# A change to a kernel

A Trainium2 kernel in raw Bass. Each change is traced through the code before it is run; then its result is given, and at the end why.

## The inputs

From the reference program:

~~~python
kernel_name = 'mk_vit_tower_d2_tok_img256_r4_d0c51f'
~~~

The reference program's inputs, by name, type and shape:

~~~text
x: float32 [64, 64, 64, 3]
L0_tok_fc0_w: float32 [3, 64]
L0_tok_fc0_b: float32 [64]
L0_tok_w1r: float32 [4, 64, 64, 16, 16]
L0_tok_w1i: float32 [4, 64, 64, 16, 16]
L0_tok_w2r: float32 [4, 64, 64, 16, 16]
L0_tok_w2i: float32 [4, 64, 64, 16, 16]
L0_tok_pw_w: float32 [4, 64, 64]
L0_tok_pw_b: float32 [4, 64]
L0_tok_gamma: float32 [4, 64]
L0_tok_beta: float32 [4, 64]
L0_tok_fc1_w: float32 [64, 128]
L0_tok_fc1_b: float32 [128]
L0_tok_fc2_w: float32 [128, 1]
L0_tok_fc2_b: float32 [1]
L0_attn_t: float32 [4]
L0_attn_w_qkv: float32 [64, 384]
L0_attn_mem_kv: float32 [2, 4, 32, 4]
L0_attn_w_out: float32 [128, 64]
L0_attn_b_out: float32 [64]
L0_attn_g_out: float32 [64]
L0_attn_g_pre: float32 [64]
L0_ffn_Wg: float32 [8, 64]
L0_ffn_bg: float32 [8]
L0_ffn_W1: float32 [8, 256, 64]
L0_ffn_b1: float32 [8, 256]
L0_ffn_W2: float32 [8, 64, 256]
L0_ffn_b2: float32 [8, 64]
L1_attn_Wq: float32 [64, 64]
L1_attn_bq: float32 [64]
L1_attn_Wk: float32 [64, 64]
L1_attn_bk: float32 [64]
L1_attn_Wv: float32 [64, 64]
L1_attn_bv: float32 [64]
L1_attn_Wo: float32 [64, 64]
L1_attn_bo: float32 [64]
L1_ffn_gate_w: float32 [64, 16]
L1_ffn_gate_b: float32 [16]
L1_ffn_w1: float32 [16, 64, 128]
L1_ffn_b1: float32 [16, 128]
L1_ffn_w2: float32 [16, 128, 64]
L1_ffn_b2: float32 [16, 64]
L1_ffn_gamma: float32 [64]
L1_ffn_beta: float32 [64]
~~~

## The kernel

This version passes the check below. Parts that the changes do not touch are left out, as marked.

~~~python
from contextlib import ExitStack
import numpy as np
import concourse.bass as bass
from concourse import mybir
F32 = mybir.dt.float32
F16 = mybir.dt.float16
ACT = mybir.ActivationFunctionType
ALU = mybir.AluOpType
AX = mybir.AxisListType
P = 128
C = 64
S = 64
# ... lines 13 to 19 left out
Q = 4
GI = 2 * Q
BK = 512
EPS = 1e-5
ENGINES = 5
def dft_constants():
# ... lines 26 to 35 left out
    g0 = np.stack([np.kron(np.eye(2), np.cos(h_ang)), np.kron(np.eye(2), -np.sin(h_ang))], 1)
    cs, sn = np.cos(w_ang), np.sin(w_ang)
    part = np.stack([np.stack([cs, -sn], 1), np.stack([sn, cs], 1)], 0)
# ... lines 39 to 50 left out
def tower_layout(x, fc0_w, fc0_b, w1r, w1i, w2r, w2i, pw_w):
    x, fc0_w, fc0_b, pw_w, w1r, w1i, w2r, w2i = (
        np.asarray(t) for t in (x, fc0_w, fc0_b, pw_w, w1r, w1i, w2r, w2i))
    B = x.shape[0]
# ... lines 55 to 72 left out
def build(nc, d, B, out):
# ... lines 74 to 76 left out
    with ExitStack() as ctx:
        def sem(name):
            return ctx.enter_context(nc.semaphore(name))
# ... lines 80 to 84 left out
        ident = sb("ident", [P, P])
# ... lines 86 to 107 left out
        def at(off, *shape, parts=P):
            n = int(np.prod(shape))
            assert off + n <= ARENA, (off, shape)
            v = arena[0:parts, off:off + n]
            if len(shape) == 2:
                v = v.rearrange("p (a b) -> p a b", a=shape[0])
            if len(shape) == 3:
                v = v.rearrange("p (a b c) -> p a b c", a=shape[0], b=shape[1])
            if len(shape) == 4:
                v = v.rearrange("p (a b c e) -> p a b c e", a=shape[0], b=shape[1], c=shape[2])
            return v
        banks = ctx.enter_context(nc.psum_tensor("bank", [P, 8, BK], F32))
        bank = [banks[:, i, :] for i in range(8)]
        phase_done = sem("phase_done")
        zeroed = sem("zeroed")
        waited = {e.engine: sem(f"waited_{n}") for n, e in (
# ... lines 124 to 140 left out
        g0 = at(1024 + B * K1 + M2 * P + 384, P)
        spec0 = [at(8192 + u * NCH * MB * MC, NCH, MB, 2, K1) for u in range(2)]
        assert 1024 + B * K1 + M2 * P + 512 <= 8192
        def sync_spectrum0(sp):
# ... lines 145 to 153 left out
            for u in range(2):
                half_p = slice(u * C, (u + 1) * C)
# ... lines 156 to 168 left out
        def tensor_spectrum0(pe):
# ... lines 170 to 174 left out
            with pe.Fori(0, NP // 2) as i:
                for u in range(2):
# ... lines 177 to 184 left out
                    for k in range(4):
                        part, wh = k // 2, k % 2
# ... lines 187 to 197 left out
        def vector_spectrum0(dve):
# ... lines 199 to 203 left out
            for u in range(2):
                half_p = slice(u * C, (u + 1) * C)
# ... lines 206 to 214 left out
            with dve.Fori(0, NB // 2 if NB > 1 else 1) as t:
                for u in range(2 if NB > 1 else 1):
                    for k in range(M2):
# ... lines 218 to 220 left out
                        dve.tensor_copy(spec0[u][:, k // 2, :, k % 2, :],
                                        bank[4 + k % 4][:].rearrange("p (b k) -> p b k", b=MB)).then_inc(fc0_copied, 1)
# ... lines 223 to 248 left out
        def sync_mix(sp, l, first):
            def load(c):
                u = c % 3
                if c > 2:
                    sp.wait_ge(mix_done, (l * NCH + c) * 2 - 4)
                sp.dma_start(s_sb[u][:, 0], spec_in[c]).then_inc(s_loaded[u], 16)
                sp.dma_start(w_sb[u], d["w_modes"][l, c]).then_inc(w_loaded[u], 16)
            def store(c):
                for v in range(2):
                    sp.wait_ge(mixed_turned, (l * NCH + c) * 8 + (4 * v + 12))
                    sp.dma_start(spec_out[2 * c + v], m_sb[c % 2][v].rearrange("p b o -> p (b o)")).then_inc(mixed_stored[c % 2], 16)
            for c in range(3):
                load(c)
            for u in range(2):
                half_p = slice(u * C, (u + 1) * C)
                for dst, name in ((gamma, "gamma"), (beta, "beta")):
                    sp.dma_start(dst[half_p, :], d[name][l].rearrange("(c a) -> c a", a=1)).then_inc(layer_loaded, 16)
                if not first:
                    sp.dma_start(wst[half_p, :], d["pw_t"][l]).then_inc(layer_loaded, 16)
                    sp.dma_start(pwb[half_p, :], d["pw_b"][l].rearrange("(c a) -> c a", a=1)).then_inc(layer_loaded, 16)
# ... lines 269 to 273 left out
            sp.sem_inc(waited[sp.engine], 1)
            for u in range(2):
                sp.wait_ge(mixed_stored[u], l * (NCH * 16) + (NCH * 16 + 32))
            sp.sem_inc(waited[sp.engine], 1)
        def tensor_mix(pe, l, first):
            for c in range(NCH):
# ... lines 280 to 284 left out
                for v in range(2):
                    pe.wait_ge(mixed_turned, n * 8 + (4 * v + 4))
                    pe.sem_inc(waited[pe.engine], 1)
# ... lines 288 to 294 left out
        def scalar_mix(act, l, first):
# ... lines 296 to 298 left out
            for c in range(NCH):
                u = c % 3
                act.wait_ge(s_loaded[u], third(l, c))
                act.activation(s_sb[u][0:C, 1], s_sb[u][C:P, 0], ACT.Copy).then_inc(imag_up, 1)
        def vector_mix(dve, l, first):
            if first:
                dve.sem_inc(mixed_turned, 8)
            def rotate(c):
                u = c % 3
                dve.wait_ge(s_loaded[u], third(l, c))
                dve.sem_inc(waited[dve.engine], 1)
                dve.tensor_copy(s_sb[u][C:P, 1], s_sb[u][0:C, 0]).then_inc(real_down, 1)
                dve.wait_ge(imag_up, l * NCH + (c + 1))
                dve.tensor_scalar(s_sb[u][C:P, 0], s_sb[u][C:P, 0], -1.0, None, ALU.mult).then_inc(imag_negated, 1)
# ... lines 313 to 347 left out
        def sync_inverse(sp, l, first):
# ... lines 349 to 354 left out
            def load_group(g, i):
# ... lines 356 to 358 left out
                sp.dma_start(grp[g % 2][:, k2].rearrange("p m b o -> p m (b o)"),
                             spec_out[k2, :, g * (GI * HB):(g + 1) * (GI * HB)].rearrange("m p x -> p m x")).then_inc(grp_loaded[g % 2], 16)
# ... lines 361 to 382 left out
        def fill_basis(eng, u):
            for par in range(2):
                eng.tensor_copy(hin[u][par][FREQ[par]].rearrange("p (h r x) -> p h r x", h=2, r=RP),
                                hpx(fb2[FREQ[par], :]).unsqueeze(2).to_broadcast([C, 2, RP, S])).then_inc(filled[u], 1)
        def gpsimd_inverse(pool, l, first):
            for par in range(2):
                pool.tensor_copy(a2[1][par][CHAN[par]], wst[CHAN[par], :].unsqueeze(2).to_broadcast([C, C, RP])).then_inc(filled[1], 1)
        def tensor_inverse(pe, l, first):
            if first:
                pe.sem_inc(y_done, 8)
            def rows(p):
# ... lines 394 to 397 left out
                pe.sem_inc(waited[pe.engine], 1)
                for r in range(2):
                    for v in range(2):
                        for par in range(2):
                            k_p = slice(v * C, (v + 1) * C)
                            mm = pe.matmul(bank[2 * v + r][FREQ[par], :], ga[k_p, r * S:(r + 1) * S],
                                           grp[p // Q % 2][k_p, :, par * Q + q, :], start=True, stop=True,
                                           tile_position=(v * C, (1 - par) * C))
# ... lines 406 to 409 left out
            def columns(p, T):
# ... lines 411 to 420 left out
                pe.sem_inc(waited[pe.engine], 1)
# ... lines 422 to 436 left out
            pe.matmul(bank[0][:, 0:1], half[:], bn[:, 0:1], start=True, stop=True).then_inc(bn_sum, 1)
            pe.wait_ge(bn_step, l * BN_STEPS + 4)
            pe.matmul(bank[1][:, 0:1], half[:], bn[:, 4:5], start=True, stop=True).then_inc(bn_sum, 1)
        BN_STEPS = 8
        def scalar_inverse(act, l, first):
# ... lines 442 to 444 left out
            def gelu(s):
# ... lines 446 to 449 left out
                if par == 0:
                    act.wait_ge(in_loaded[v], l * (NP * 16) + (p * 16 + 16))
                    act.sem_inc(waited[act.engine], 1)
# ... lines 453 to 466 left out
            for par in range(2):
                act.activation(a2[0][par][CHAN[par]], wst[CHAN[par], :].unsqueeze(2).to_broadcast([C, C, RP]),
                               ACT.Copy).then_inc(filled[0], 1)
# ... lines 470 to 478 left out
            act.sem_inc(waited[act.engine], 1)
            act.activation(bn[:, 6:7], bn[:, 5:6], ACT.Sqrt).then_inc(bn_root, 1)
        def vector_inverse(dve, l, first):
# ... lines 482 to 484 left out
            def turn(p, i):
                n = l * NP + p
                v, half_c, par = i // 4, i // 2 % 2, i % 2
                if i == 0:
                    dve.wait_ge(rows_done, n + 1)
                    dve.wait_ge(y_done, n * 4 + 4)
                c0 = half_c * 16
                dve.transpose(a2[p % 2][par][FREQ[par], v * 32 + c0:v * 32 + c0 + 16, :],
                              banks[FREQ[par], 2 * v:2 * v + 2, :].rearrange("p r (k c) -> p c r k", k=M2)[:, c0:c0 + 16]
                              ).then_inc(rows_turned, 1)
            def moments(p, t):
# ... lines 496 to 498 left out
                dve.bn_stats(stats[:, p * 48 + 6 * t:p * 48 + 6 * t + 6],
                             by_half(yout[p % 2])[:, T // 2, h, T % 2 * BK:T % 2 * BK + BK]).then_inc(y_seen, 1)
# ... lines 501 to 514 left out
            base = l * BN_STEPS
            dve.wait_ge(y_seen, (l + 1) * (NP * 8) + 16)
            dve.sem_inc(waited[dve.engine], 1)
            dve.bn_aggr(bn[:, 0:2], stats[:]).then_inc(bn_step, 1)
            dve.wait_ge(bn_step, base + 1)
            dve.tensor_copy(bn[:, 2:3], bn[:, 0:1]).then_inc(bn_step, 1)
            dve.wait_ge(bn_sum, l * 2 + 1)
            dve.tensor_tensor(bn[:, 3:4], bn[:, 0:1], bank[0][:, 0:1], ALU.subtract).then_inc(bn_step, 1)
            dve.wait_ge(bn_step, base + 3)
            dve.scalar_tensor_tensor(out=bn[:, 4:5], in0=bn[:, 3:4], scalar=bn[:, 3:4], in1=bn[:, 1:2],
                                     op0=ALU.mult, op1=ALU.add).then_inc(bn_step, 1)
            dve.wait_ge(bn_sum, l * 2 + 2)
            dve.tensor_scalar(bn[:, 5:6], bank[1][:, 0:1], EPS, None, ALU.add).then_inc(bn_step, 1)
            dve.wait_ge(bn_root, l + 1)
            dve.reciprocal(bn[:, 7:8], bn[:, 6:7]).then_inc(bn_step, 1)
            dve.wait_ge(bn_step, base + 6)
            dve.tensor_tensor(scale[:], bn[:, 7:8], gamma[:], ALU.mult).then_inc(bn_step, 1)
            dve.wait_ge(bn_step, base + 7)
            dve.tensor_tensor(bn[:, 8:9], scale[:], bank[0][:, 0:1], ALU.mult).then_inc(bn_step, 1)
            dve.wait_ge(bn_step, base + 8)
            dve.tensor_tensor(shift[:], beta[:], bn[:, 8:9], ALU.subtract).then_inc(stat_taken, 1)
            dve.wait_ge(stat_taken, l + 1)
            dve.sem_inc(waited[dve.engine], 1)
# ... lines 538 to 543 left out
        FO = Q * PX
# ... lines 545 to 549 left out
        def sync_forward(sp, lf):
            def load(F, g, q):
                sp.wait_ge(px_turned, (F * Q + q) * 4 + 4)
                sp.dma_start(hf[q], y_dram[g * Q + q]).then_inc(f_loaded[q], 16)
            def store(F, g):
                sp.wait_ge(hdft_turned, F * (2 * Q) + (2 * Q + 2))
                sp.dma_start(spec_in[:, :, g * GI:(g + 1) * GI, :].rearrange("h p b m -> p h (b m)"),
                             xs[g % 2].rearrange("p h b m k -> p h (b m k)")).then_inc(spec_stored[g % 2], 16)
# ... lines 558 to 566 left out
            sp.sem_inc(waited[sp.engine], 1)
        def tensor_forward(pe, lf):
            def w_dft(n, q):
                pe.wait_ge(px_turned, n * 4 + (4 * Q + 4))
                pe.wait_ge(wdft_turned, n * 2 + 2)
                pe.sem_inc(waited[pe.engine], 1)
# ... lines 573 to 580 left out
            def h_dft(n, q):
                pe.wait_ge(wdft_turned, n * 2 + 4)
                pe.wait_ge(hdft_turned, n * 2 + 2)
                pe.sem_inc(waited[pe.engine], 1)
# ... lines 585 to 611 left out
        def vector_forward(dve, lf):
            def px_turn(p, v):
                dve.wait_ge(f_ready, lf * (NP * 4) + (p * 4 + v + 1))
                row = v % 2 * 32 + v // 2 * 16
                dve.transpose(hT[p % 2][:, :, row:row + 16, :].rearrange("p s h c -> p h s c"),
                              hf[p % Q][:, v * 2 * BK:(v + 1) * 2 * BK].rearrange("p (h s x) -> p h s x", h=16, s=2)).then_inc(px_turned, 1)
# ... lines 618 to 646 left out
        HO = FO
# ... lines 648 to 650 left out
        HO += 64
        tokb = [at(HO + u * BK, BK) for u in range(2)]
        RG = GI * 8
        TB = 8
        STEPS = Q * TB
        LAG = 3
        def sync_head(sp):
            for g in range(NG):
                for q in range(Q):
# ... lines 660 to 665 stand in the diff
                g, q, t = n // STEPS, n // TB % Q, n % TB
                pe.wait_ge(e_ready, (g * Q + q) * 2 + t // 4 + 1)
                if n >= NB_F:
                    pe.wait_ge(fc1_gelu, n - NB_F + 1)
                for par in range(2):
                    half_p = slice(par * C, (par + 1) * C)
                    mm = pe.matmul(bank[2 * (n % NB_F) + par], fc1[half_p, :], hf[q][half_p, t * BK:(t + 1) * BK],
                                   start=True, stop=True)
                mm.then_inc(fc1_done, 1)
            def second(n):
# ... lines 676 to 679 left out
                for j in range(4):
                    par, t2 = j // 2, j % 2
                    row = w // 4 * 4 + w % 2 * 2 + w // 2 % 2
                    mm = pe.matmul(bank[6 + g % 2][32 * j:32 * j + 32, :], win[:, 31 - row:63 - row],
                                   gb[(n + t2) % NB_G][:, par * BK:(par + 1) * BK], start=(w == 0), stop=(w == 15),
                                   tile_position=(0, 32 * j))
# ... lines 686 to 711 left out
        def vector_head(dve):
# ... lines 713 to 715 left out
            for g in range(NG):
# ... lines 717 to 719 left out
                dve.tensor_scalar(tokb[g % 2], bank[6 + g % 2], fc2b[:], None, ALU.add).then_inc(tok_ready, 1)
# ... lines 721 to 727 left out
                pool.wait_ge(tok_stored[u], NG // 2 * 64)
        tok = nc.dram_tensor("tok", [B * S, S], F32, kind="Internal").ap().rearrange("(a r) x -> a (r x)", r=GI)
        NT = B * S // P
        TG = NT // 4
        HD, HEADS, MEM = 32, 4, 4
        HID = HEADS * HD
        E0, E1 = 8, 16
        h_tok = at(0, NT, C)
# ... lines 736 to 742 stand in the diff
        gpre_b = at(TO, C); TO += C
        gout_b = at(TO, C); TO += C
        bout_b = at(TO, C); TO += C
        memk = at(TO, MEM); TO += MEM
# ... lines 747 to 753 stand in the diff
        w2 = [at(TO, 16, C), at(TO + 16 * C, 16, C)]; TO += 32 * C
        b2 = [at(TO, C, parts=E0), at(TO + C, C, parts=E1)]; TO += 2 * C
        wqT, wkT, wvT, woT = (at(TO + i * C, C, parts=C) for i in range(4)); TO += 4 * C
        wqk0 = at(TO, 2, parts=C); TO += 2
        bqk0_b = at(TO, 2); TO += 2
        bq_c, bk_c = at(TO, 1, parts=C), at(TO + 1, 1, parts=C); TO += 2
        bv_b, bo_b, gamma_b, beta_b = (at(TO + i * C, C) for i in range(4)); TO += 4 * C
# ... lines 761 to 772 stand in the diff
            return v.unsqueeze(2).to_broadcast([P, NT, C])
# ... lines 774 to 782 stand in the diff
            load(gout_b, row("g_out").to_broadcast([P, C]))
            load(bout_b, row("b_out").to_broadcast([P, C]))
            load(memk, d["mem_k"])
            for u in range(4):
                load(vmem[u // 2][u % 2], d["mem_v"].unsqueeze(1).to_broadcast([MEM, GI // 2, HID]))
# ... lines 788 to 795 stand in the diff
                load(w2[m], d[f"w2_{m}"])
                load(b2[m], d[f"b2_{m}"])
            for dst, name in ((wqT, "wq_t"), (wkT, "wk_t"), (wvT, "wv_t"), (woT, "wo_t")):
                load(dst, d[name])
            load(wqk0, d["wqk0"])
            load(fold_y, d["c_fold"])
            load(bqk0_b, row("bqk0").to_broadcast([P, 2]))
            load(bq_c, d["bq"].rearrange("(c a) -> c a", a=1))
# ... lines 804 to 810 stand in the diff
            dve.tensor_reduce(red[:, 0, :], src, AX.X, ALU.add).then_inc(ln_step, 1)
            dve.wait_ge(ln_step, base + LN["sum"])
            dve.tensor_scalar(red[:, 1, :], red[:, 0, :], -1.0 / C, None, ALU.mult).then_inc(ln_step, 1)
            dve.wait_ge(ln_step, base + LN["mean"])
            dve.tensor_tensor(dst, src, over_c(red[:, 1, :]), ALU.add).then_inc(ln_step, 1)
            dve.wait_ge(ln_step, base + LN["centre"])
            dve.tensor_tensor(sq, dst, dst, ALU.mult).then_inc(ln_step, 1)
            dve.wait_ge(ln_step, base + LN["square"])
            dve.tensor_reduce(red[:, 2, :], sq, AX.X, ALU.add).then_inc(ln_step, 1)
            dve.wait_ge(ln_step, base + LN["sumsq"])
            dve.tensor_scalar(red[:, 3, :], red[:, 2, :], 1.0 / C, EPS, ALU.mult, ALU.add).then_inc(ln_step, 1)
            dve.wait_ge(ln_step, base + LN["root"])
            dve.reciprocal(red[:, 5, :], red[:, 4, :]).then_inc(ln_step, 1)
            dve.wait_ge(ln_step, base + LN["inverse"])
            dve.tensor_tensor(dst, dst, over_c(red[:, 5, :]), ALU.mult).then_inc(ln_step, 1)
            dve.wait_ge(ln_step, base + LN["scale"])
        def scalar_norm(act, k):
            act.wait_ge(ln_step, k * NLN + LN["var"])
            act.activation(red[:, 4, :], red[:, 3, :], ACT.Sqrt).then_inc(ln_step, 1)
        RMS, NRMS = steps("square", "sumsq", "root", "floor", "inverse", "scale")
        def vector_rms(dve, k, src):
            base = k * NRMS
            dve.tensor_tensor(sq, src, src, ALU.mult).then_inc(rms_step, 1)
            dve.wait_ge(rms_step, base + RMS["square"])
            dve.tensor_reduce(red[:, 2, :], sq, AX.X, ALU.add).then_inc(rms_step, 1)
            dve.wait_ge(rms_step, base + RMS["root"])
            dve.tensor_scalar(red[:, 5, :], red[:, 4, :], 1e-12, None, ALU.max).then_inc(rms_step, 1)
            dve.wait_ge(rms_step, base + RMS["floor"])
            dve.reciprocal(red[:, 6, :], red[:, 5, :]).then_inc(rms_step, 1)
            dve.wait_ge(rms_step, base + RMS["inverse"])
            dve.tensor_scalar(red[:, 7, :], red[:, 6, :], float(C) ** 0.5, None, ALU.mult).then_inc(rms_step, 1)
            dve.wait_ge(rms_step, base + RMS["scale"])
        def scalar_rms(act, k):
            act.wait_ge(rms_step, k * NRMS + RMS["sumsq"])
            act.activation(red[:, 4, :], red[:, 2, :], ACT.Sqrt).then_inc(rms_step, 1)
        A, NA = steps("xr", "xn", "turn", "xT", "proj", "k_max", "k_top", "k_sub", "k_exp", "k_sum", "k_inv", "kT", "kT_copy",
                      "ctx", "ctx_scale", "ctx_mask", "q_max", "q_sub", "q_exp", "q_sum", "q_inv", "q_scale", "q_norm",
                      "qT", "qT_copy", "att", "att_copy", "out", "out_bias")
        lane_bank = (bank[0:4], bank[4:8])
        next_free = [work]
        def lanes(*shape, parts=P):
# ... lines 852 to 858 stand in the diff
        kTs = lanes(GI, HID, parts=C + MEM)
        ctx_s = lanes(GI, HID)
        qs = lanes(4, HID)
        qst = lanes(4, 16)
        qT = lanes(BK)
        attT = lanes(BK)
        SCALE = HD ** -0.5
        def tensor_attention(pe):
            with pe.Fori(0, TG // 2) as r:
                def at_(u, s):
                    pe.wait_ge(attn_step[u], r * NA + A[s])
                    pe.sem_inc(waited[pe.engine], 1)
# ... lines 871 to 910 left out
        def scalar_attention(act):
            with act.Fori(0, TG // 2) as r:
                at_ = lambda u, s: act.wait_ge(attn_step[u], r * NA + A[s])
                for u in range(2):
                    at_(u, "turn")
                    act.activation(xTs[u], lane_bank[u][0][0:C, :], ACT.Copy).then_inc(attn_step[u], 1)
# ... lines 917 to 923 left out
                    c.then_inc(attn_step[u], 1)
                for u in range(2):
                    at_(u, "q_sub")
                    act.activation(qs[u], qs[u], ACT.Exp).then_inc(attn_step[u], 1)
                for u in range(2):
                    at_(u, "qT")
                    act.activation(qT[u], lane_bank[u][1][:], ACT.Copy).then_inc(attn_step[u], 1)
                for u in range(2):
# ... lines 932 to 938 stand in the diff
            vector_norm(dve, 0, h_tok, x_tok)
            vector_rms(dve, 0, x_tok)
            with dve.Fori(0, TG // 2) as r:
                at_ = lambda u, s: dve.wait_ge(attn_step[u], r * NA + A[s])
                then = lambda u, ins: ins.then_inc(attn_step[u], 1)
                k_of = lambda u: lane_bank[u][1][:].rearrange("p (b n) -> p b n", b=GI)
                q_of = lambda u: lane_bank[u][2][:].rearrange("p (a e) -> p a e", e=HD)
                qs_of = lambda u: qs[u].rearrange("p t (a e) -> p (t a) e", e=HD)
# ... lines 947 to 1003 left out
            for u in range(2):
                dve.wait_ge(attn_step[u], TG // 2 * NA + 1)
            vector_rms(dve, 1, o_tok)
            for i, (a, b) in enumerate(((o_tok, over_c(red[:, 7, :])), (o_tok, row4(gout_b, NT)))):
                dve.tensor_tensor(a, a, b, ALU.mult).then_inc(attn_end, 1)
                dve.wait_ge(attn_end, i + 1)
            dve.tensor_tensor(o_tok, o_tok, x_tok, ALU.add).then_inc(attn_end, 1)
            dve.wait_ge(attn_end, 3)
            dve.tensor_tensor(h_tok, h_tok, o_tok, ALU.add).then_inc(attn_end, 1)
# ... lines 1013 to 1067 stand in the diff
            def pick(s, one, i, n):
                then(dve.tensor_reduce(tp[:, i, :], s, AX.X, ALU.max))
                at_("m" + n)
                then(dve.tensor_tensor(one, s, e(tp[:, i, :]), ALU.is_equal))
                at_("eq" + n)
                then(dve.tensor_tensor(w, one, rk, ALU.mult))
                at_("rk" + n)
                then(dve.tensor_reduce(tp[:, 2, :], w, AX.X, ALU.max))
# ... lines 1076 to 1081 stand in the diff
            then(dve.tensor_tensor(lo, sc, w, ALU.mult))
            at_("rest")
            then(dve.scalar_tensor_tensor(out=lo, in0=o1, scalar=-3.0e38, in1=lo, op0=ALU.mult, op1=ALU.add))
            at_("low")
            pick(lo, o2, 1, "2")
            then(dve.tensor_tensor(tp[:, 3, :], tp[:, 1, :], tp[:, 0, :], ALU.subtract))
            at_("p")
            then(dve.tensor_scalar(tp[:, 5, :], tp[:, 4, :], 1.0, None, ALU.add))
            at_("p1")
            then(dve.reciprocal(tp[:, 6, :], tp[:, 5, :]))
            at_("r1")
            then(dve.tensor_tensor(tp[:, 7, :], tp[:, 4, :], tp[:, 6, :], ALU.mult))
            at_("r2")
            then(dve.tensor_tensor(w, o1, e(tp[:, 6, :]), ALU.mult))
            at_("c1")
# ... lines 1097 to 1103 stand in the diff
        ST = 8
        NST = TG * ST
        PAIRS = (4, 8)
        AHEAD = 2
        def pair_of(m, i):
            return m * TG * PAIRS[0] + i // HT[m]
# ... lines 1110 to 1117 stand in the diff
        def tensor_experts(pe, m):
# ... lines 1119 to 1139 stand in the diff
                if i % ST == 0 and g0 + G > 1:
                    pe.wait_ge(ysum_copied, g0 + G - 1)
                pe.wait_ge(relu_done[n % 2], n // 2 + 1)
                for a in range(2):
                    mm = pe.matmul(bank[6 + G % 2][a * C:(a + 1) * C, :], w2[m][:, (i % ST // H * 2 + a) * H + i % H, :],
                                   hid[n % 4][:, a * BK:(a + 1) * BK], start=(i % ST == 0), stop=(a == 1 and i % ST == ST - 1),
# ... lines 1146 to 1201 stand in the diff
                    act.wait_ge(hid_done, n + 1)
# ... lines 1203 to 1211 stand in the diff
        def vector_experts(dve, m):
# ... lines 1213 to 1244 stand in the diff
                    dve.wait_ge(hid_done, n + 1)
                    if n >= 4:
                        dve.wait_ge(ex_used, n - 3)
# ... lines 1248 to 1255 stand in the diff
        next_free[0] = work
        qT1, kT1 = lanes(BK, parts=C), lanes(BK, parts=C)
        v1 = lanes(GI, C, parts=C)
        zt = lanes(4, 2)
        mk = lanes(4)
        pr = lanes(4, C)
        ps_ = lanes(4, 4)
        pT = lanes(BK, parts=C)
        oT = lanes(BK, parts=C)
        ob = lanes(4, C)
        def tensor_self(pe):
            with pe.Fori(0, TG // 2) as r:
                def at_(u, s):
                    pe.wait_ge(self_step[u], r * NF + F[s])
                    pe.sem_inc(waited[pe.engine], 1)
# ... lines 1271 to 1306 left out
        def scalar_self(act):
            with act.Fori(0, TG // 2) as r:
                at_ = lambda u, s: act.wait_ge(self_step[u], r * NF + F[s])
                for u in range(2):
                    at_(u, "turn")
                    act.activation(xTs[u], lane_bank[u][0][0:C, :], ACT.Copy).then_inc(self_step[u], 1)
# ... lines 1313 to 1318 left out
                for u in range(2):
                    at_(u, "pT")
                    act.activation(pT[u], lane_bank[u][2][0:C, :], ACT.Copy).then_inc(self_step[u], 1)
                for u in range(2):
                    at_(u, "att")
                    act.activation(oT[u], lane_bank[u][3][0:C, :], ACT.Copy).then_inc(self_step[u], 1)
        def vector_self(dve):
            with dve.Fori(0, TG // 2) as r:
# ... lines 1327 to 1365 left out
                for u in range(2):
                    at_(u, "out")
                    then(u, dve.tensor_tensor(ob[u], lane_bank[u][0][:, 0:4 * C].rearrange("p (t c) -> p t c", t=4), row4(bo_b), ALU.add))
                for u in range(2):
                    at_(u, "bias")
                    hg = h_tok[:, bass.ds(r * 8 + 4 * u, 4), :]
                    then(u, dve.tensor_tensor(hg, hg, ob[u], ALU.add))
            for u in range(2):
                dve.wait_ge(self_step[u], TG // 2 * NF + 1)
# ... lines 1375 to 1393 stand in the diff
            scalar_rms(act, 1)
            for m in range(2):
                if m == 1:
                    scalar_norm(act, 2)
                    scalar_self(act)
# ... lines 1399 to 1408 stand in the diff
                if m == 1:
# ... lines 1410 to 1417 stand in the diff
                if m == 0:
                    dve.tensor_tensor(h_tok, h_tok, o_tok, ALU.add).then_inc(fin_step, 1)
                    dve.wait_ge(fin_step, 1)
            dve.tensor_scalar(x_tok[:, :, C - 1], x63, 1.0, None, ALU.mult).then_inc(ones_set, 1)
            dve.wait_ge(ones_set, 4)
            dve.tensor_tensor(x_tok, x_tok, o_tok, ALU.add).then_inc(fin_step, 1)
            dve.wait_ge(fin_step, 2)
            vector_norm(dve, 4, x_tok, o_tok)
            dve.tensor_tensor(o_tok, o_tok, row4(gamma_b, NT), ALU.mult).then_inc(fin_step, 1)
            dve.wait_ge(fin_step, 3)
            dve.tensor_tensor(o_tok, o_tok, row4(beta_b, NT), ALU.add).then_inc(fin_step, 1)
            dve.wait_ge(fin_step, 4)
            dve.tensor_tensor(h_tok, h_tok, o_tok, ALU.add).then_inc(fin_step, 2)
# ... lines 1431 to 1524 left out
def pair_layout(w, b):
    E, _, H = w.shape
# ... lines 1527 to 1529 left out
def kernel(x, **inputs):
# ... lines 1531 to 1549 left out
    E, H, _ = W1.shape
# ... lines 1551 to 1567 left out
    B = x.shape[0]
# ... lines 1569 to 1572 left out
~~~

## The check

Each version is built for the chip and then run in the instruction-level simulator with its race detector on. The run must end, and the outputs must be finite and agree with the reference within bounds. A version can fail by a data race, a semaphore race, a deadlock, NaN or inf, wrong values, a read of memory that it has not written, or a refusal by the build. The simulator fills memory that was never written with NaN and refuses most reads of bytes that still belong to an earlier tile.

## Change 1, to the kernel above

~~~diff
--- before.py
+++ after.py
@@ -660,6 +660,8 @@
                     if g > 0:
                         sp.wait_ge(fc1_done, (g - 1) * STEPS + q * TB + TB)
                     sp.dma_start(hf[q], y_dram[g * Q + q]).then_inc(e_loaded[q], 16)
+                if g == 1:
+                    sync_load_weights(sp)
         def tensor_head(pe):
             pe.wait_ge(fc2_ready, 2)
             def first(n):
@@ -736,7 +738,8 @@
         x_tok = at(NT * C, NT, C)
         o_tok = at(2 * NT * C, NT, C)
         sq = at(3 * NT * C, NT, C)
-        TO = 4 * NT * C
+        work = 4 * NT * C
+        TO = HO + 2 * BK
         red = at(TO, 8, NT); TO += 8 * NT
         wqkv = at(TO, 3 * HID, parts=C); TO += 3 * HID
         w_out = at(TO, C); TO += C
@@ -747,7 +750,7 @@
         memk_max = at(TO, 4); TO += 4
         headmask = at(TO, HID); TO += HID
         wg = [at(TO, E0, parts=C), at(TO + E0, E1, parts=C)]; TO += E0 + E1
-        bg_b = [at(TO, E0), at(TO + E0, E1)]; TO += E0 + E1
+        wg63 = [at(TO, E0, parts=C), at(TO + E0, E1, parts=C)]; TO += E0 + E1
         w1 = [at(TO, 8, P), at(TO + 8 * P, 8, P)]; TO += 2 * 8 * P
         w63 = [at(TO, 8, P), at(TO + 8 * P, 8, P)]; TO += 2 * 8 * P
         fold_y = at(TO, C); TO += C
@@ -761,12 +764,11 @@
         rank = at(TO, E1); TO += E1
         xgs = [at(TO + u * 4 * C, 4, C) for u in range(2)]; TO += 8 * C
         xTs = [at(TO + u * BK, BK, parts=C) for u in range(2)]; TO += 2 * BK
-        xg, xT = xgs[0], xTs[0]
-        work = TO
-        tok_loaded, ln_step, rms_step = sem("tok_loaded"), sem("ln_step"), sem("rms_step")
+        upper = TO
+        tok_loaded, tail_loaded, ln_step, rms_step = sem("tok_loaded"), sem("tail_loaded"), sem("ln_step"), sem("rms_step")
         attn_step = [sem("attn_step_even"), sem("attn_step_odd")]
         self_step = [sem("self_step_even"), sem("self_step_odd")]
-        gate_step, top_step, attn_end = sem("gate_step"), sem("top_step"), sem("attn_end")
+        top_step, attn_end = sem("top_step"), sem("attn_end")
         def steps(*names):
             return {n: i + 2 for i, n in enumerate(names)}, len(names)
         def over_c(v):
@@ -774,9 +776,10 @@
         def row4(v, n=4, w=C):
             return v.unsqueeze(1).to_broadcast([v.shape[0], n, w])
         def sync_load_tokens(sp):
-            load = lambda dst, src: sp.dma_start(dst, src).then_inc(tok_loaded, 16)
+            sp.dma_start(h_tok, tok.rearrange("a (r x) -> (a r) x", r=GI).rearrange("(t p) c -> p t c", p=P)).then_inc(tok_loaded, 16)
+        def sync_load_weights(sp):
+            load = lambda dst, src: sp.dma_start(dst, src).then_inc(tail_loaded, 16)
             row = lambda name: d[name].rearrange("(a c) -> a c", a=1)
-            load(h_tok, tok.rearrange("a (r x) -> (a r) x", r=GI).rearrange("(t p) c -> p t c", p=P))
             load(wqkv, d["w_qkv"])
             load(w_out, d["w_out"])
             load(gpre_b, row("g_pre").to_broadcast([P, C]))
@@ -788,8 +791,9 @@
             load(headmask, d["c_headmask"])
             load(rank, d["c_rank"].to_broadcast([P, E1]))
             for m in range(2):
-                load(wg[m], d[f"wg{m}"])
-                load(bg_b[m], row(f"bg{m}").to_broadcast([P, (E0, E1)[m]]))
+                load(wg[m][0:C - 1], d[f"wg{m}"][0:C - 1])
+                load(wg[m][C - 1:C], row(f"bg{m}"))
+                load(wg63[m][0:C - 1], d[f"wg{m}"][C - 1:C].to_broadcast([C - 1, (E0, E1)[m]]))
                 load(w1[m], d[f"w1_{m}"])
                 for a in range(2):
                     load(w63[m][a * C:a * C + C - 1].rearrange("p i h -> p (i h)"), d[f"w63_{m}"][a:a + 1].to_broadcast([C - 1, 8 * P]))
@@ -804,7 +808,7 @@
             load(bk_c, d["bk"].rearrange("(c a) -> c a", a=1))
             for dst, name in ((bv_b, "bv"), (bo_b, "bo"), (gamma_b, "ln_gamma"), (beta_b, "ln_beta")):
                 load(dst, row(name).to_broadcast([P, C]))
-        N_TOK = 16 * (7 + 4 + 2 + 14 + 4 + 3 + 2 + 4)
+        N_TAIL = 16 * (6 + 4 + 2 + 16 + 4 + 3 + 2 + 4)
         LN, NLN = steps("sum", "mean", "centre", "square", "sumsq", "var", "root", "inverse", "scale")
         def vector_norm(dve, k, src, dst):
             base = k * NLN
@@ -852,7 +856,9 @@
             n, start = int(np.prod(shape)), next_free[0]
             next_free[0] += 2 * n
             return [at(start + u * n, *shape, parts=parts) for u in range(2)]
+        next_free[0] = upper
         vkv = [lanes(4, HID) for u in range(2)]
+        next_free[0] = work
         vmem = [[v[C:C + MEM] for v in lane] for lane in vkv]
         ke = lanes(GI, C + MEM)
         kst = lanes(4, GI)
@@ -932,7 +938,8 @@
                     at_(u, "att")
                     act.activation(attT[u], lane_bank[u][2][:], ACT.Copy).then_inc(attn_step[u], 1)
         def vector_attention(dve):
-            dve.wait_ge(tok_loaded, N_TOK)
+            dve.wait_ge(tok_loaded, 16)
+            dve.wait_ge(tail_loaded, N_TAIL)
             dve.tensor_reduce(memk_max[:, 0:1], memk, AX.X, ALU.max).then_inc(attn_step[0], 1)
             dve.wait_ge(attn_step[0], 1)
             dve.sem_inc(attn_step[1], 1)
@@ -1013,55 +1020,104 @@
             dve.wait_ge(attn_end, 4)
         ME = (E0, E1)
         HT = (2, 1)
-        G, NGS = steps("xg", "turn", "xT", "gate", "score")
         T_, NTS = steps("m1", "eq1", "rk1", "top1", "oh1", "keep", "rest", "low", "m2", "eq2", "rk2", "top2", "oh2",
                         "diff", "p", "p1", "r1", "r2", "c1", "c2", "comb")
         W = work
-        score, s2, oh1, oh2, tw = (at(W + i * NT * E1, NT, E1) for i in range(5)); W += 5 * NT * E1
+        s2, oh1, oh2, tw = (at(W + i * NT * E1, NT, E1) for i in range(4)); W += 4 * NT * E1
         comb = at(W, NT, E1); W += NT * E1
         tp = at(W, 8, NT); W += 8 * NT
         hid = [at(W + i * 2 * BK, 2 * BK) for i in range(4)]; W += 8 * BK
-        x_sc = [at(W + i * 4 * P, 4, 2, C) for i in range(3)]; W += 12 * P
-        xeT = [at(W + i * BK, BK) for i in range(3)]; W += 3 * BK
-        combT = at(W, BK, parts=E1); W += BK
+        xe = [at(W + i * BK, BK) for i in range(3)]; W += 3 * BK
+        xT2 = at(W, TG, BK); W += TG * BK
+        combT = at(W, TG, BK, parts=E1); W += TG * BK
         yT = at(W, BK); W += BK
         x63 = at(W, NT); W += NT
-        w1_ready, ones_set, x_scaled, x_turned, x_copied = (
-            sem("w1_ready"), sem("ones_set"), sem("x_scaled"), sem("x_turned"), sem("x_copied"))
-        hid_done, ex_used, relu_done = sem("hid_done"), sem("ex_used"), [sem("relu_by_act"), sem("relu_by_dve")]
-        c_turned, c_copied = sem("c_turned"), sem("c_copied")
+        assert W <= HO + 2 * BK
+        combB = [at(upper + i * 8 * BK, 8, BK) for i in range(2)]
+        comb_dram = [nc.dram_tensor(f"comb{m}", [(E0, E1)[m], TG * BK], F32, kind="Internal").ap() for m in range(2)]
+        w1_ready, ones_set, x_turned, x_copied = sem("w1_ready"), sem("ones_set"), sem("x_turned"), sem("x_copied")
+        score_done, c_turned, c_copied = sem("score_done"), sem("c_turned"), sem("c_copied")
+        comb_stored = [sem(f"comb_stored{g}") for g in range(TG)]
+        comb_loaded = [[sem(f"comb_loaded{u}{h}") for h in range(2)] for u in range(2)]
+        x_scaled, hid_done, ex_used, relu_done = sem("x_scaled"), sem("hid_done"), sem("ex_used"), [sem("relu_by_act"), sem("relu_by_dve")]
         y_sum, ysum_copied, ysum_turned, ysum_taken = sem("y_sum"), sem("ysum_copied"), sem("ysum_turned"), sem("ysum_taken")
+        FREE = (0, 2, 3, 4)
         def tensor_gate(pe, m):
-            with pe.Fori(0, TG) as g:
-                def at_(s):
-                    pe.wait_ge(gate_step, (m * TG + g) * NGS + G[s])
-                    pe.sem_inc(waited[pe.engine], 1)
-                at_("xg")
+            E = ME[m]
+            def turn(g):
+                if g > 3:
+                    pe.wait_ge(x_copied, m * TG + g - 3)
                 for t in range(4):
-                    mm = pe.transpose(bank[0][0:C, t * P:(t + 1) * P], xg[:, t, :], ident[:])
-                mm.then_inc(gate_step, 1)
-                at_("xT")
+                    for a in range(2):
+                        mm = pe.matmul(bank[FREE[g % 4]][a * C:(a + 1) * C, t * P:(t + 1) * P], x_tok[:, g * 4 + t, :], ident[:],
+                                       start=True, stop=True, tile_position=(0, a * C))
+                mm.then_inc(x_turned, 1)
+            def scores(g):
+                pe.wait_ge(x_copied, m * TG + g + 1)
                 for t in range(4):
-                    mm = pe.matmul(bank[1][:, t * ME[m]:(t + 1) * ME[m]], xT[:, t * P:(t + 1) * P], wg[m], start=True, stop=True)
-                mm.then_inc(gate_step, 1)
+                    mm = pe.matmul(bank[1][:, (g * 4 + t) * E:(g * 4 + t + 1) * E], xT2[0:C, g, t * P:(t + 1) * P], wg[m],
+                                   start=True, stop=True)
+                mm.then_inc(score_done, 1)
+            pe.wait_ge(w1_ready, 6)
+            pe.wait_ge(ones_set, 1 + 2 * m)
+            for g in range(3):
+                turn(g)
+            for g in range(TG):
+                if g + 3 < TG:
+                    turn(g + 3)
+                scores(g)
+        def tensor_comb(pe, m):
+            pe.wait_ge(top_step, m * NTS + T_["comb"])
+            for g in range(TG):
+                if g > 3:
+                    pe.wait_ge(c_copied, m * TG + g - 3)
+                for t in range(4):
+                    mm = pe.transpose(bank[FREE[g % 4]][0:ME[m], t * P:(t + 1) * P], comb[:, g * 4 + t, 0:ME[m]], ident[:])
+                mm.then_inc(c_turned, 1)
         def scalar_gate(act, m):
-            with act.Fori(0, TG) as g:
-                act.wait_ge(gate_step, (m * TG + g) * NGS + G["turn"])
-                act.activation(xT, bank[0][0:C, :], ACT.Copy).then_inc(gate_step, 1)
-        def vector_gate(dve, m):
-            with dve.Fori(0, TG) as g:
-                base = (m * TG + g) * NGS
-                dve.wait_ge(gate_step, base + 1)
-                dve.tensor_scalar(xg, x_tok[:, bass.ds(g * 4, 4), :], 1.0, None, ALU.mult).then_inc(gate_step, 1)
-                dve.wait_ge(gate_step, base + G["gate"])
-                dve.tensor_tensor(score[:, bass.ds(g * 4, 4), 0:ME[m]], bank[1][:, 0:4 * ME[m]].rearrange("p (t e) -> p t e", t=4),
-                                  row4(bg_b[m], 4, ME[m]), ALU.add).then_inc(gate_step, 1)
+            for g in range(TG):
+                act.wait_ge(x_turned, m * TG + g + 1)
+                act.activation(xT2[:, g, :], bank[FREE[g % 4]], ACT.Copy).then_inc(x_copied, 1)
+        def scalar_comb(act, m):
+            for g in range(TG):
+                act.wait_ge(c_turned, m * TG + g + 1)
+                act.activation(combT[0:ME[m], g, :], bank[FREE[g % 4]][0:ME[m], :], ACT.Copy).then_inc(c_copied, 1)
+        def sync_comb(sp, m):
+            pairs = PAIRS[m]
+            by_pair = comb_dram[m].rearrange("(p a) n -> a p n", a=2)
+            def store(g):
+                sp.wait_ge(c_copied, m * TG + g + 1)
+                sp.dma_start(comb_dram[m][:, g * BK:(g + 1) * BK], combT[0:ME[m], g, :]).then_inc(comb_stored[g], 16)
+            def load(g):
+                sp.wait_ge(comb_stored[g], (m + 1) * 16)
+                if g > 1:
+                    sp.wait_ge(x_scaled, m * TG * PAIRS[0] + (g - 1) * pairs)
+                for h in range(2):
+                    part = slice(h * pairs // 2, (h + 1) * pairs // 2)
+                    for a in range(2):
+                        sp.dma_start(combB[g % 2][a * C:(a + 1) * C, part],
+                                     by_pair[a:a + 1, part, g * BK:(g + 1) * BK].to_broadcast([C, pairs // 2, BK])
+                                     ).then_inc(comb_loaded[g % 2][h], 16)
+            store(0)
+            load(0)
+            store(1)
+            load(1)
+            for g in range(2, TG):
+                store(g)
+            for g in range(2, TG):
+                load(g)
+        def vector_ones(dve, m):
+            if m == 1:
+                dve.tensor_scalar(x63, x_tok[:, :, C - 1], 1.0, None, ALU.mult).then_inc(ones_set, 1)
+                dve.wait_ge(ones_set, 2)
+            dve.memset(x_tok[:, :, C - 1:C], 1.0).then_inc(ones_set, 1)
         def vector_top2(dve, m):
             E = ME[m]
             base = m * NTS
+            score = bank[1][:, 0:NT * E].rearrange("p (t e) -> p t e", t=NT)
             f = lambda v: v[:, :, 0:E]
             e = lambda v: v.unsqueeze(2).to_broadcast([P, NT, E])
-            sc, lo, o1, o2, w, cb = (f(v) for v in (score, s2, oh1, oh2, tw, comb))
+            sc, lo, o1, o2, w, cb = score, f(s2), f(oh1), f(oh2), f(tw), f(comb)
             rk = rank[:, 0:E].unsqueeze(1).to_broadcast([P, NT, E])
             at_ = lambda s: dve.wait_ge(top_step, base + T_[s])
             then = lambda ins: ins.then_inc(top_step, 1)
@@ -1076,6 +1132,7 @@
                 at_("top" + n)
                 then(dve.tensor_tensor(one, w, e(tp[:, 2, :]), ALU.is_equal))
                 at_("oh" + n)
+            dve.wait_ge(score_done, (m + 1) * TG)
             pick(sc, o1, 0, "1")
             then(dve.tensor_scalar(w, o1, -1.0, 1.0, ALU.mult, ALU.add))
             at_("keep")
@@ -1097,7 +1154,6 @@
             then(dve.tensor_tensor(lo, o2, e(tp[:, 7, :]), ALU.mult))
             at_("c2")
             then(dve.tensor_tensor(cb, w, lo, ALU.add))
-            at_("comb")
         def scalar_top2(act, m):
             act.wait_ge(top_step, m * NTS + T_["diff"])
             act.activation(tp[:, 4, :], tp[:, 3, :], ACT.Exp).then_inc(top_step, 1)
@@ -1110,8 +1166,9 @@
         def last_step(k):
             return 2 * k + 2 if k < TG * PAIRS[0] else NST + k - TG * PAIRS[0] + 1
         def gpsimd_weights(pool):
-            pool.wait_ge(tok_loaded, N_TOK)
+            pool.wait_ge(tail_loaded, N_TAIL)
             for m in range(2):
+                pool.tensor_tensor(wg[m][0:C - 1], wg[m][0:C - 1], wg63[m][0:C - 1], ALU.subtract).then_inc(w1_ready, 1)
                 for a in range(2):
                     rows = slice(a * C, a * C + C - 1)
                     pool.tensor_tensor(w1[m][rows], w1[m][rows], w63[m][rows], ALU.subtract).then_inc(w1_ready, 1)
@@ -1119,21 +1176,14 @@
             E, H = ME[m], HT[m]
             first_pair, pairs = m * TG * PAIRS[0], TG * PAIRS[m]
             n0, g0 = m * NST, m * TG
-            def turn(k):
-                pe.wait_ge(x_scaled, k + 1)
-                if k > 0:
-                    pe.wait_ge(x_copied, k)
-                for t in range(4):
-                    mm = pe.transpose(bank[0][:, t * P:(t + 1) * P], x_sc[k % 3][:, t].rearrange("p a c -> p (a c)"), ident[:])
-                mm.then_inc(x_turned, 1)
             def hidden(i):
                 n, k = n0 + i, pair_of(m, i)
-                pe.wait_ge(x_copied, k + 1)
+                pe.wait_ge(x_scaled, k + 1)
                 if n > 1:
                     pe.wait_ge(relu_done[n % 2], n // 2)
                 for a in range(2):
                     half_p = slice(a * C, (a + 1) * C)
-                    mm = pe.matmul(bank[2 + n % 2 * 2 + a], w1[m][half_p, i % ST, :], xeT[k % 3][half_p, :], start=True, stop=True)
+                    mm = pe.matmul(bank[2 + n % 2 * 2 + a], w1[m][half_p, i % ST, :], xe[k % 3][half_p, :], start=True, stop=True)
                 mm.then_inc(hid_done, 1)
             def second(i):
                 n, G = n0 + i, i // ST
@@ -1146,56 +1196,36 @@
                                    tile_position=(0, a * C))
                 mm.then_inc(ex_used, 1)
             def bias(G):
-                pe.wait_ge(c_copied, g0 + G + 1)
-                pe.matmul(bank[6 + G % 2][0:C, :], b2[m], combT[0:E], start=False, stop=True,
+                pe.matmul(bank[6 + G % 2][0:C, :], b2[m], combT[0:E, G, :], start=False, stop=True,
                           tile_position=(0, 0)).then_inc(y_sum, 1)
-            def turn_comb(G):
+            def turn_y(G):
+                pe.wait_ge(ysum_copied, g0 + G + 1)
                 if g0 + G > 0:
                     pe.wait_ge(ysum_taken, g0 + G)
                 for t in range(4):
-                    mm = pe.transpose(bank[1][0:E, t * P:(t + 1) * P], comb[:, G * 4 + t, 0:E], ident[:])
-                mm.then_inc(c_turned, 1)
-            def turn_y(G):
-                pe.wait_ge(ysum_copied, g0 + G + 1)
-                pe.wait_ge(c_copied, g0 + G + 1)
-                for t in range(4):
                     mm = pe.matmul(bank[1][:, t * C:(t + 1) * C], yT[:, t * P:(t + 1) * P], fold_y, start=True, stop=True)
                 mm.then_inc(ysum_turned, 1)
-            pe.wait_ge(w1_ready, 4)
-            for k in range(AHEAD):
-                turn(first_pair + k)
+            pe.wait_ge(c_copied, g0 + TG)
             for i in range(NST + 2):
                 G, S_ = i // ST, i % ST
                 if i < NST:
                     hidden(i)
-                    k = pair_of(m, i) + AHEAD
-                    if i % H == 0 and k < first_pair + pairs:
-                        turn(k)
                 if i >= 2:
                     second(i - 2)
                     if (i - 2) % ST == ST - 1:
                         bias((i - 2) // ST)
                 if S_ == 4 and G > 0:
                     turn_y(G - 1)
-                if S_ == 6:
-                    turn_comb(G)
             turn_y(TG - 1)
         def scalar_experts(act, m):
             H = HT[m]
             first_pair, pairs = m * TG * PAIRS[0], TG * PAIRS[m]
             n0, g0 = m * NST, m * TG
-            def copy_x(k):
-                act.wait_ge(x_turned, k + 1)
-                if k >= 3:
-                    act.wait_ge(hid_done, last_step(k - 3))
-                act.activation(xeT[k % 3], bank[0], ACT.Copy).then_inc(x_copied, 1)
             def copy_y(G):
                 act.wait_ge(y_sum, g0 + G + 1)
                 if g0 + G > 0:
                     act.wait_ge(ysum_turned, g0 + G)
                 act.activation(yT, bank[6 + G % 2], ACT.Copy).then_inc(ysum_copied, 1)
-            for k in range(AHEAD):
-                copy_x(first_pair + k)
             for i in range(NST):
                 G, S_, n = i // ST, i % ST, n0 + i
                 if n % 2 == 0:
@@ -1203,9 +1233,6 @@
                     if n >= 4:
                         act.wait_ge(ex_used, n - 3)
                     act.activation(hid[n % 4], banks[:, 2:4, :].rearrange("p a b -> p (a b)"), ACT.Relu).then_inc(relu_done[0], 1)
-                k = pair_of(m, i) + AHEAD
-                if i % H == 0 and k < first_pair + pairs:
-                    copy_x(k)
                 if S_ == 2 and G > 0:
                     copy_y(G - 1)
             copy_y(TG - 1)
@@ -1213,32 +1240,24 @@
             E, H = ME[m], HT[m]
             first_pair, pairs = m * TG * PAIRS[0], TG * PAIRS[m]
             n0, g0 = m * NST, m * TG
-            if m == 1:
-                dve.tensor_scalar(x63, x_tok[:, :, C - 1], 1.0, None, ALU.mult).then_inc(ones_set, 1)
-                dve.wait_ge(ones_set, 2)
-            dve.memset(x_tok[:, :, C - 1:C], 1.0).then_inc(ones_set, 1)
-            dve.wait_ge(ones_set, 1 + 2 * m)
             def scale_x(k):
                 G, p = (k - first_pair) // PAIRS[m], (k - first_pair) % PAIRS[m]
+                h = p // (PAIRS[m] // 2)
+                if p % (PAIRS[m] // 2) == 0:
+                    dve.wait_ge(comb_loaded[G % 2][h], (m * TG // 2 + G // 2) * 32 + 32)
                 if k >= 3:
-                    dve.wait_ge(x_turned, k - 2)
-                dve.tensor_tensor(x_sc[k % 3], x_tok[:, G * 4:G * 4 + 4, :].unsqueeze(2).to_broadcast([P, 4, 2, C]),
-                                  comb[:, G * 4:G * 4 + 4, 2 * p:2 * p + 2].unsqueeze(3).to_broadcast([P, 4, 2, C]),
-                                  ALU.mult).then_inc(x_scaled, 1)
-            def copy_comb(G):
-                dve.wait_ge(c_turned, g0 + G + 1)
-                if g0 + G > 0:
-                    dve.wait_ge(y_sum, g0 + G)
-                dve.tensor_scalar(combT[0:E], bank[1][0:E, :], 1.0, None, ALU.mult).then_inc(c_copied, 1)
+                    dve.wait_ge(hid_done, last_step(k - 3))
+                dve.tensor_tensor(xe[k % 3], xT2[:, G, :], combB[G % 2][:, p, :], ALU.mult).then_inc(x_scaled, 1)
             def take_y(G):
                 dve.wait_ge(ysum_turned, g0 + G + 1)
                 dve.tensor_scalar(o_tok[:, G * 4:G * 4 + 4, :], bank[1][:, 0:4 * C].rearrange("p (t c) -> p t c", t=4),
                                   1.0, None, ALU.mult).then_inc(ysum_taken, 1)
-            for k in range(3):
+            dve.wait_ge(x_copied, g0 + TG)
+            for k in range(AHEAD):
                 scale_x(first_pair + k)
             for i in range(NST):
                 G, S_, n = i // ST, i % ST, n0 + i
-                k = pair_of(m, i) + 3
+                k = pair_of(m, i) + AHEAD
                 if i % H == 0 and k < first_pair + pairs:
                     scale_x(k)
                 if n % 2 == 1:
@@ -1248,8 +1267,6 @@
                     dve.tensor_scalar(hid[n % 4], banks[:, 4:6, :].rearrange("p a b -> p (a b)"), 0.0, None, ALU.max).then_inc(relu_done[1], 1)
                 if S_ == 5 and G > 0:
                     take_y(G - 1)
-                if S_ == 6:
-                    copy_comb(G)
             take_y(TG - 1)
         F, NF = steps("xg", "turn", "xT", "proj", "qT", "kT", "v", "zero_sum", "zero_test", "mask", "score", "s_max", "s_sub", "s_exp",
                       "s_sum", "s_inv", "s_mask", "s_norm", "pT", "pT_copy", "att", "att_copy", "out", "bias", "add")
@@ -1375,19 +1392,24 @@
         fin_step, out_stored = sem("fin_step"), sem("out_stored")
         def tail_sync(sp):
             sync_load_tokens(sp)
+            for m in range(2):
+                sync_comb(sp, m)
             sp.wait_ge(fin_step, 6)
             sp.dma_start(out.rearrange("(t p) c -> p t c", p=P), h_tok).then_inc(out_stored, 16)
             sp.wait_ge(out_stored, 16)
         def tail_tensor(pe):
-            pe.wait_ge(tok_loaded, N_TOK)
+            pe.wait_ge(tok_loaded, 16)
+            pe.wait_ge(tail_loaded, N_TAIL)
             tensor_attention(pe)
             for m in range(2):
                 if m == 1:
                     tensor_self(pe)
                 tensor_gate(pe, m)
+                tensor_comb(pe, m)
                 tensor_experts(pe, m)
         def tail_scalar(act):
-            act.wait_ge(tok_loaded, N_TOK)
+            act.wait_ge(tok_loaded, 16)
+            act.wait_ge(tail_loaded, N_TAIL)
             scalar_norm(act, 0)
             scalar_rms(act, 0)
             scalar_attention(act)
@@ -1399,10 +1421,11 @@
                 scalar_norm(act, (1, 3)[m])
                 scalar_gate(act, m)
                 scalar_top2(act, m)
+                scalar_comb(act, m)
                 scalar_experts(act, m)
             scalar_norm(act, 4)
         def tail_vector(dve):
-            for s in (ln_step, rms_step, gate_step, top_step, *self_step):
+            for s in (ln_step, rms_step, top_step, *self_step):
                 dve.sem_inc(s, 1)
             vector_attention(dve)
             for m in range(2):
@@ -1410,8 +1433,7 @@
                     vector_norm(dve, 2, h_tok, x_tok)
                     vector_self(dve)
                 vector_norm(dve, (1, 3)[m], h_tok, x_tok)
-                vector_gate(dve, m)
-                dve.wait_ge(gate_step, (m + 1) * (TG * NGS) + 1)
+                vector_ones(dve, m)
                 vector_top2(dve, m)
                 vector_experts(dve, m)
                 dve.wait_ge(ysum_taken, (m + 1) * TG)
~~~

### Trace

1. Hunks in order.
   - `sync_head` calls `sync_load_weights` at `g == 1`.
   - Weights move to `TO = HO + 2 * BK`; scratch begins at `work = 4 * NT * C`.
   - `wg63` replaces `bg_b`. `upper` holds `vkv`. `gate_step`, `xg` and `xT` go.
   - Loads split into `tok_loaded` (one DMA) and `tail_loaded` (`N_TAIL`); gate bias becomes row 63 of `wg`.
   - New scratch: `xe`, `xT2`, `combT` for all groups, `combB` at `upper`, `comb_dram`.
   - Gate: static loops, banks `FREE = (0, 2, 3, 4)`, scores in bank 1.
   - New `tensor_comb`, `scalar_comb`, `sync_comb`, `vector_ones`; top-2 reads PSUM scores.
   - Pool subtracts in `wg`. Experts scale transposed x by `combB`; the x and comb transposes leave the expert loop. Tail calls follow.

2. Does `N_TAIL` match? Singles before `vmem`: wqkv, w_out, gpre_b, gout_b, bout_b, memk = 6. vmem is 4, headmask and rank 2. Per m: two wg rows, wg63, w1, two w63, w2, b2 = 8, so 16. Then 4, 3, 2, 4. The sum is 41, and 41*16 = 656 equals the formula. Each wait takes the full total, the only value the Trainium skill's DMA page accepts as "all landed".

3. Do early loads overwrite live head data? `tokb` ends at `HO + 2*BK`, exactly where `red` begins; `vkv` lies higher. `hf`, at least, is below. Buffers on the left-out lines just before `HO += 64` are not visible, but `HO` marks their end. The call at g=1 follows `sp.wait_ge(fc1_done, ...)`, so head work is already running; the phase barrier itself is left out. Nothing printed in the head uses bytes above `tokb`.

4. Scratch size: is the lower region enough? `NT*E1 <= 512` gives NT = 32 and TG = 8 as the largest case. W = 8192 + 2048 + 512 + 256 + 4096 + 1536 + 4096 + 4096 + 512 + 32 = 25376. `hf` takes 4*4096 = 16384, then the `gb` buffers, 64 and 1024. The assert guards it; the `gb` count and ARENA are left out, so no total can be formed. Self lanes sum to 6200 floats from `work`, clear of `xT2` and `upper`.

5. Gate algebra: LN output without affine sums to zero over C, so x·w + b equals the sum over c<63 of x_c(w_c - w_63), plus b. `vector_ones` puts 1.0 in column 63, `wg` row 63 is the bias, Pool subtracts `wg63` on rows 0..62. All those rows are DMA-written first. `w1_ready` gets 3 per m = 6, and PE waits for 6. `ones_set`: m=0 gives 1 and PE waits for 1; m=1 gives 2, then 3, and PE waits for 3; the final restore gives 4. Column 63 is safe.

6. Gate banks. Turns 0,1,2,3 fill banks 0,2,3,4; turn 4 waits `x_copied >= 1`, turn 7 waits 4: each names the copy of turn g-4. Scores g waits for g+1. At m=1 every count carries 8. The two halves sit in different quadrants, and no group accumulates, so `start=True` clears only bits, not earlier columns, as the Trainium skill's PSUM page states. Bank 1 is read by DVE only after `score_done >= (m+1)*8`. Each DVE instruction on `sc` has one PSUM input, the legal number.

7. Comb turns. PE waits `top_step >= m*21 + 22`, the `comb` increment, which also closes all DVE reads of bank 1 before `turn_y` writes it. Reuse of bank 0 for comb is behind scores(7), which waited for all x copies. Comb turn 4 waits `c_copied >= 1`. Experts wait for `g0 + 8`, hence bank 2 to 4 reads have ended. The removed `at_("comb")` guarded DVE; DVE does not read `comb` afterwards, and its later rewrite at m=1 follows the comb_loaded chain.

8. DRAM round trip. `store(g)` waits `c_copied >= 8m+g+1`; `load(g)` waits `comb_stored[g] >= 16(m+1)` before reading the same columns. `(p a) n -> a p n` puts expert 2p+a in half a, both halves of `xT2` hold x, so the product matches w1's halves. Nonnegative comb passes through relu, and row 63 carries comb times the hidden bias.

9. `comb_loaded` counts: each (u,h) gets two DMAs, 32 per load. G=0 waits 32, G=2 waits 64, G=6 waits 128; m=1, G=0 waits (4+0)*32+32 = 160, four loads plus one. Could load G+2 mix its increments in? load(2) waits `x_scaled >= pairs`, reached only after DVE has waited on both halves of G=0 and read them. load(7) waits 6*pairs past the base. At m=1 the first two loads are behind `top_step`, itself behind m=0's DVE reads. `upper` under `vkv` is likewise behind attention. That suspicion ends here.

10. Expert ring. m=0: scale_x(3) at i=2 waits `hid_done >= last_step(0)` = 2, the second hidden step of pair 0. A middle k=16 waits last_step(13) = 28, matching steps 26 and 27. m=1: first_pair 32, k=35 waits last_step(32) = 64+0+1 = 65, issued at i=1, when PE needs only xe 32 and the relu of n=62. The last, k=95, waits last_step(92) = 125. PE waits `x_scaled >= k+1` before reading. No overwrite occurs.

11. Deadlock? At m=1, i, DVE wants hidden step i-1. PE's previous iteration wants relu i-4 and, at S_=4, `ysum_copied`, supplied by ACT at S_=2 after bias at iteration 8G+1. turn_y(G-1) wants `ysum_taken` for G-2, issued at S_=5 of the previous group. Group G+1's first scale wants load(G+1), which needs only group G-1 scaled. SP's load(0) before store(1) needs no later engine action. The chain advances.

12. m=1 rewrites: ACT writes `xT2` after PE turns, after `ones_set` 3, after DVE finished m=0. ACT writes `combT` after the same PE has done m=0 bias matmuls; m=0 stores were waited for by loads. `h_tok` final addition and `fin_step` are untouched.

13. Weighing: no printed fault emerges. The riskiest access is reuse of `combB[g % 2]`, closed by `sp.wait_ge(x_scaled, m * TG * PAIRS[0] + (g - 1) * pairs)`. Remaining doubt is the unprinted arena sizes and head barrier. The forecast is a pass.

Verdict before the run: it passes the check (chance of passing: 84 in 100).

### Result

The version passed the check. It also gave the right result on a Trainium2 chip.

## Why change 1 passed

A near version failed with a semaphore race:

~~~text
SemaphoreRace: SP (I-1359) waits for semaphore $197 comb_stored >= 48, which can be met by SP (I-1347) (incremented it to 48) and also by SP (I-1357) (incremented it to 128): on hardware the wait may pass after either.
~~~

From that version to this one:

~~~diff
--- before.py
+++ after.py
@@ -1037,5 +1037,6 @@
         comb_dram = [nc.dram_tensor(f"comb{m}", [(E0, E1)[m], TG * BK], F32, kind="Internal").ap() for m in range(2)]
         w1_ready, ones_set, x_turned, x_copied = sem("w1_ready"), sem("ones_set"), sem("x_turned"), sem("x_copied")
-        score_done, c_turned, c_copied, comb_stored = sem("score_done"), sem("c_turned"), sem("c_copied"), sem("comb_stored")
+        score_done, c_turned, c_copied = sem("score_done"), sem("c_turned"), sem("c_copied")
+        comb_stored = [sem(f"comb_stored{g}") for g in range(TG)]
         comb_loaded = [[sem(f"comb_loaded{u}{h}") for h in range(2)] for u in range(2)]
         x_scaled, hid_done, ex_used, relu_done = sem("x_scaled"), sem("hid_done"), sem("ex_used"), [sem("relu_by_act"), sem("relu_by_dve")]
@@ -1087,7 +1088,7 @@
             def store(g):
                 sp.wait_ge(c_copied, m * TG + g + 1)
-                sp.dma_start(comb_dram[m][:, g * BK:(g + 1) * BK], combT[0:ME[m], g, :]).then_inc(comb_stored, 16)
+                sp.dma_start(comb_dram[m][:, g * BK:(g + 1) * BK], combT[0:ME[m], g, :]).then_inc(comb_stored[g], 16)
             def load(g):
-                sp.wait_ge(comb_stored, (m * TG + g + 1) * 16)
+                sp.wait_ge(comb_stored[g], (m + 1) * 16)
                 if g > 1:
                     sp.wait_ge(x_scaled, m * TG * PAIRS[0] + (g - 1) * pairs)
~~~

Most exposed is the DRAM round trip of `comb_dram`. After the first two groups SP issues `store(2)` to the last store without waiting for any store to land, then `load(2)` reads back group 2's columns. What holds is one semaphore per group: `comb_stored[g]` gets 16 from `store(g)`, and `load(g)` waits `(m + 1) * 16`. In m = 0 only that store can meet the wait. In m = 1 the second increment is issued after SP has passed its wait for 16, so 32 means the new store.

The near version had one `comb_stored`, with load(2) waiting for 3 * 16 = 48. Stores 2 to 7 were in flight together, taking the count up to 8 * 16 = 128. The message names SP I-1347, reaching 48, and SP I-1357, reaching 128: likely the third and the eighth store. A later store's increments could thus fill the count while store 2 had not landed.

The deciding rule is in the message (a wait that different increments, in no fixed order, can meet) and in the Trainium skill's DMA page: completion is not FIFO per issuing engine, and where a wait counts only some of the DMAs in flight together, those it leaves out need another semaphore. A stale or early read of `comb_dram` in the near version on a chip is not run. This version gave the right result on the chip.

The trace in hindsight. Step 8 touches the deciding pair with "`load(g)` waits `comb_stored[g] >= 16(m+1)`" but never asks whether another store could meet that wait; step 9 puts that question to `comb_loaded` only. Step 13 names the reuse of `combB[g % 2]` as riskiest, while the near run broke at `comb_stored`. Step 11 is incomplete: `hidden(i-1)` itself needs the relu of step i-3, which DVE or ACT has issued earlier. The recounts hold: 41 loads make 656, W is 25376, the self lanes 6200, `last_step(92)` 125. Steps 3 and 4 leaned on unprinted buffers, ARENA and the head barrier; the pass settles those for this build and these inputs.

To carry over. When several DMAs are in flight before the first wait, check for each wait whether another DMA's increments could fill its count; a cumulative count on one shared semaphore that leaves out a DMA in flight together with the counted ones does not name one transfer, even when all are issued from one engine.
